# A change to a kernel

A Trainium2 kernel in raw Bass. Each change is traced through the code before it is run; then its result is given, and at the end why.

## The inputs

From the reference program:

~~~python
kernel_name = 'mk_seq_postln_d1_jaxref_r4_a902ff'
_drawn_inputs = setup_inputs
def setup_inputs(seed: int=0):
    np.random.seed(seed)
    _w = jnp.asarray
    def _L0_attn_setup():
        import jax, jax.numpy as jnp
        import numpy as np
        DIM = 256
        N_HEADS = 16
        HEAD_DIM = DIM // N_HEADS
        SCALE = HEAD_DIM ** (-0.5)
        key = jax.random.key(seed)
        k1, k2, k3 = jax.random.split(key, 3)
        x = jax.random.normal(k1, (4, 512, DIM), dtype=jnp.float32)
        w_qkv = jax.random.normal(k2, (DIM, 3 * DIM), dtype=jnp.float32) * DIM ** (-0.5)
        w_proj = jax.random.normal(k3, (DIM, DIM), dtype=jnp.float32) * DIM ** (-0.5)
        b_proj = jnp.zeros((DIM,), dtype=jnp.float32)
        return {'x': x, 'w_qkv': w_qkv, 'w_proj': w_proj, 'b_proj': b_proj}
    _L0_attn_in = _L0_attn_setup()
    def _L0_ffn_setup():
        import jax, jax.numpy as jnp
        import numpy as np
        B, C, D = (2, 512, 256)
        I = 512
        E, K = (8, 2)
        CF = 1.25
        key = jax.random.key(seed)
        k1, k2, k3, k4 = jax.random.split(key, 4)
        scale = 0.02
        return {'hidden_states': jax.random.normal(k1, (B, C, D), jnp.float32), 'Wg': jax.random.normal(k2, (E, D), jnp.float32) * scale, 'W1': jax.random.normal(k3, (E, D, 2 * I), jnp.float32) * scale, 'W2': jax.random.normal(k4, (E, I, D), jnp.float32) * scale}
    _L0_ffn_in = _L0_ffn_setup()
    _d = {'L0_attn_x': _L0_attn_in['x'], 'L0_attn_w_qkv': _L0_attn_in['w_qkv'], 'L0_attn_w_proj': _L0_attn_in['w_proj'], 'L0_attn_b_proj': _L0_attn_in['b_proj'], 'L0_ffn_Wg': _L0_ffn_in['Wg'], 'L0_ffn_W1': _L0_ffn_in['W1'], 'L0_ffn_W2': _L0_ffn_in['W2']}
    _x0 = _d['L0_attn_x']
    _d['L0_attn_x'] = jax.random.normal(jax.random.fold_in(jax.random.key(seed), 1), (32, 512, 256), dtype=_x0.dtype)
    del _x0
    return _d
def setup_inputs(seed=0):
    import zlib
    import numpy as np
    out = dict(_drawn_inputs(seed))
    spreads = {'L0_attn_b_proj': (0.0, 0.1)}
    factors = {'L0_ffn_Wg': 3.652, 'L0_ffn_W1': 3.188, 'L0_ffn_W2': 3.181}
    for name, (base, spread) in spreads.items():
        noise = np.random.default_rng([zlib.crc32(name.encode()), seed]).standard_normal(out[name].shape)
        drawn = base * np.exp(spread * noise) if base else spread * noise
        out[name] = jnp.asarray(drawn.astype(out[name].dtype))
    for name, factor in factors.items():
        out[name] = (out[name] * factor).astype(out[name].dtype)
    return out
~~~

## The kernel

This version passes the check below. Parts that the changes do not touch are left out, as marked.

~~~python
from contextlib import ExitStack
import concourse.bass as bass
from concourse import mybir
P = 128
TILES = 4
SEQ = P * TILES
DIM = 256
KT = DIM // P
HEADS = 16
HD = DIM // HEADS
GROUPS = 4
HG = HEADS // GROUPS
GP = HG * HD
TERMS = 3
STACK = TERMS * HD
AUG = 2
HALF = P // 2
PAIRS = HG // 2
UNITS = HG * TILES
ALL = GROUPS * UNITS
RING = 8
ROWS = 3
EXPERTS = 8
# ... lines 24 to 26 left out
SCALE = HD ** -0.5
EPS = 1e-5
ROW = DIM + 4
C_ID, C_DIFF, C_G1, C_E0 = DIM, DIM + 1, DIM + 2, DIM + 3
COL = 32
FAR = 1 << 20
F32 = mybir.dt.float32
F32R = mybir.dt.float32r
BF16 = mybir.dt.bfloat16
U32 = mybir.dt.uint32
ALU = mybir.AluOpType
ACT = mybir.ActivationFunctionType
# ... lines 39 to 59 stand in the diff
    for step_ in order_:
        if isinstance(step_, int):
            STEPS.append(("pair", c_ // TILES, HG * (c_ % TILES) + step_))
        else:
            STEPS.append(("values" if step_ == "pv" else "round", c_, step_))
NAMES = [step_[2] for step_ in STEPS if step_[0] == "round"]
OFFSETS = {"xT": 1, "qk": 1, "v": 1, "turn": -1, "oT": -1, "proj": -1, "peak": 0,
# ... lines 67 to 73 stand in the diff
PIECES = [piece_ for n_ in NAMES for piece_ in pieces_of(n_)]
BY_DVE = [piece_ for piece_ in PIECES if piece_[0].rstrip("0123") in BY_DVE_KINDS]
BY_ACT = [piece_ for piece_ in PIECES if piece_ not in BY_DVE]
BANKS = 7
TURNS = []
for kind_, where_, which_ in STEPS:
    if kind_ == "pair":
        TURNS += [("rows", where_ * UNITS + which_), ("cols", where_ * UNITS + which_)]
    elif kind_ == "round":
        TURNS += [("round", piece_) for piece_ in pieces_of(which_)]
PLACE = {turn: i for i, turn in enumerate(TURNS)}
# ... lines 85 to 93 left out
def wait_emptied(engine, s_free, by_and_value):
    by, value = by_and_value
    wait(engine, s_free[by], value)
class Iteration:
    def __init__(self, pair, odd, n_seq, filling=False):
# ... lines 99 to 101 left out
        self.odd = odd % 2
        self.known = isinstance(pair, int)
        self.n_seq = n_seq
    def on(self, offset):
        return not self.known or 0 <= self.b + offset < self.n_seq
    def counted(self, last, shift, items, offset):
        total = 0
        for c in range(-1, self.b + shift + 1):
            for item in items:
                total += 0 <= c + offset(item) < self.n_seq
                if c == self.b + shift and item == last:
# ... lines 113 to 116 left out
    def emptied(self, name, shift=0, piece=-1):
        last = pieces_of(name)[piece]
        by = int(last in BY_DVE)
        return by, self.counted(last, shift, BY_DVE if by else BY_ACT, lambda piece: OFFSET[piece[0]])
    def pairs(self, offset):
        return (self.pair + (self.odd + offset) // 2) * 16 + 16
    def bank(self, turn):
        return (self.b * len(TURNS) + PLACE[turn]) % BANKS
    def before(self, turn):
        i, ago = PLACE[turn] - BANKS, 0
        while True:
            if i < 0:
                i, ago = i + len(TURNS), ago + 1
            kind, which = TURNS[i]
# ... lines 131 to 162 left out
def attention(nc, x, w_qkv, w_proj, b_proj, w_gate, x1_dram, table, stacks, probs, weights):
    n_seq = x.shape[0]
    cap = table.shape[0] // EXPERTS
    per = cap // SEQ
    assert cap % SEQ == 0 and per % 2 == 0 and per <= n_seq - 2
# ... lines 168 to 170 left out
    with ExitStack() as ctx:
        def sb(name, shape, dt=F32):
            return ctx.enter_context(nc.sbuf_tensor(name, shape, dt))
# ... lines 174 to 177 left out
        ps = [psum(f"ps{i}", [P, SEQ]) for i in range(BANKS)]
        ps_pv = psum("ps_pv", [P, SEQ])
        ident = sb("ident", [P, P])
        before = sb("before", [P, P], BF16)
# ... lines 182 to 184 left out
        w_in = sb("w_in", [P, KT, 3 * DIM])
        w_qk_hi = sb("w_qk_hi", [P, KT, 4, P], F32R)
        w_qk_lo = sb("w_qk_lo", [P, KT, 4, P], F32R)
        w_v_hi = sb("w_v_hi", [P, KT, DIM], F32R)
        w_v_lo = sb("w_v_lo", [P, KT, DIM], F32R)
        w_out = sb("w_out", [P, KT, DIM])
        bias = sb("bias", [P, DIM])
        gate_rows = sb("gate_rows", [EXPERTS, DIM])
        gate_t = sb("gate_t", [P, KT, COL])
        blank = sb("blank", [P, TILES, ROW])
        xs = [sb(f"xs{i}", [P, TILES, DIM]) for i in range(2)]
        xb = [sb(f"xb{i}", [P, TILES, DIM]) for i in range(2)]
        x_t = sb("x_t", [P, KT, SEQ])
        x_t_hi = sb("x_t_hi", [P, KT, SEQ], F32R)
        x_t_lo = sb("x_t_lo", [P, KT, SEQ], F32R)
        qk = [sb(f"qk{i}", [P, 2, SEQ]) for i in range(2)]
        v_part = sb("v_part", [P, SEQ])
        qk_hi = [sb(f"qk_hi{i}", [P, 4, SEQ], F32R) for i in range(2)]
        qk_lo = [sb(f"qk_lo{i}", [P, 4, SEQ], F32R) for i in range(2)]
        v = [sb(f"v{i}", [P, TILES, HEADS, HD + 1]) for i in range(2)]
        q_stack, k_stack = stacks[:GROUPS], stacks[GROUPS:]
        peak = [sb(f"peak{i}", [P, UNITS]) for i in range(2)]
# ... lines 207 to 214 stand in the diff
        stats = sb("stats", [P, TILES, 6])
        mv = sb("mv", [P, TILES, 2])
        var_eps = sb("var_eps", [P, TILES])
        rstd = sb("rstd", [P, TILES])
        row = [sb(f"row{i}", [P, TILES, ROW]) for i in range(2)]
        x1_t = sb("x1_t", [P, KT, SEQ])
        logit_t = sb("logit_t", [P, SEQ // 2])
        logit = sb("logit", [P, TILES, EXPERTS])
# ... lines 223 to 262 left out
        s_free = [sem("s_free_act"), sem("s_free_dve")]
        s_xhi, s_xlo = sem("s_xhi"), sem("s_xlo")
        s_hi, s_lo = sem("s_hi"), sem("s_lo")
        s_qk, s_v = sem("s_qk"), sem("s_v")
        s_rsum, s_o = sem("s_rsum"), sem("s_o")
# ... lines 268 to 283 left out
        def _(sp):
            sp.dma_start(xs[0][:].rearrange("p t c -> p (t c)"), x_rows[0]).then_inc(s_x[0], 16)
            sp.dma_start(w_in[:], w_qkv.rearrange("(k p) n -> p k n", p=P)).then_inc(s_weights, 16)
            sp.dma_start(w_out[:], w_proj.rearrange("(k p) n -> p k n", p=P)).then_inc(s_weights, 16)
            sp.dma_start(gate_rows[:], w_gate).then_inc(s_weights, 16)
            sp.dma_start(bias[:], b_proj.rearrange("(a n) -> a n", a=1).to_broadcast([P, DIM])).then_inc(s_weights, 16)
            sp.dma_start(xs[1][:].rearrange("p t c -> p (t c)"), x_rows[1]).then_inc(s_x[1], 16)
            def body(it):
                b = it.b
                for s in range(4):
                    g, off = (s + 1) % 4, 0 if s < 3 else 1
                    if it.on(off):
                        wait(sp, s_cols, (b + (off - 1)) * 64 + (UNITS * (g + 1)))
# ... lines 297 to 303 left out
                        for half_ in range(2):
                            part = slice(first + half_ * (GP // 2), first + (half_ + 1) * (GP // 2))
                            for r, (a, c) in enumerate([(hi, hi), (lo, hi), (hi, lo)]):
                                rows = slice(HALF * half_ + HD * r, HALF * half_ + HD * (r + 1))
                                sp.dma_start(q_stack[g][rows].bitcast(F32), a[part, m, :].bitcast(F32)).then_inc(s_stack[g], 16)
                                sp.dma_start(k_stack[g][rows].bitcast(F32), c[part, 2 + m, :].bitcast(F32)).then_inc(s_stack[g], 16)
                    g, off = (s - 1) % 4, 0 if s > 0 else -1
                    if it.on(off):
                        wait_emptied(sp, s_free, it.emptied(f"peak{g}"))
                        for half_ in range(2):
                            rows = slice(HALF * half_ + STACK, HALF * half_ + STACK + AUG)
                            sp.dma_start(q_stack[g][rows].bitcast(F32),
                                         peak_rows[g % 2][half_ * UNITS:(half_ + 1) * UNITS]).then_inc(s_aug[g], 16)
                    if s == 0 and it.on(-2):
                        wait(sp, s_x1, (b - 1) * TILES)
                        settle(sp, s_waited_sp)
                        sp.dma_start(x1_rows[b - 2], row[it.odd][:, :, 0:DIM]).then_inc(s_y, 16)
                    if s == 3 and it.on(2) and not (it.known and b < 0):
                        wait(sp, s_xb, b + 1)
                        settle(sp, s_waited_sp)
                        if it.on(0):
                            sp.wait_ge(s_full, it.full("xT", -1))
                            settle(sp, s_waited_sp)
                        sp.dma_start(xs[it.odd][:].rearrange("p t c -> p (t c)"), x_rows[b + 2]).then_inc(s_x[it.odd], 16)
                    if s == 3 and it.known and b == n_seq:
                        sp.wait_ge(s_pv, n_seq * UNITS)
# ... lines 330 to 340 left out
        def _(pool):
            pool.memset(ident[:], 0.0).then_inc(s_const, 1)
# ... lines 343 to 351 left out
            pool.affine_select(out=ident[:], in_=ident[:], compare_op=ALU.not_equal, fill=1.0, base=0,
# ... lines 353 to 357 left out
            for g in range(GROUPS):
                for half_ in range(2):
                    rows = slice(HALF * half_ + 32, HALF * half_ + HALF)
                    if g + half_ == 0:
                        pool.wait_ge(s_blank, 2)
                    else:
                        pool.wait_ge(s_pad, 2 * g + half_)
                    pool.memset(k_stack[g][rows].bitcast(F32), 1.0).then_inc(s_pad, 1)
            pool.wait_ge(s_pad, 2 * GROUPS)
# ... lines 367 to 372 stand in the diff
                        pool.tensor_copy(x_t_hi[:, n, :], x_t[:, n, :]).then_inc(s_xhi, 1)
                        pool.wait_ge(s_xhi, (b + 1) * KT + (n + 1))
                        pool.tensor_tensor(x_t_lo[:, n, :], x_t[:, n, :], x_t_hi[:, n, :].bitcast(F32),
# ... lines 376 to 381 stand in the diff
                        pool.tensor_copy(qk_hi[par][:, n, :], qk[n % 2][:, 0]).then_inc(s_hi, 1)
                        pool.wait_ge(s_hi, (b + 1) * 4 + (n + 1))
                        pool.tensor_tensor(qk_lo[par][:, n, :], qk[n % 2][:, 0], qk_hi[par][:, n, :].bitcast(F32),
                                           ALU.subtract).then_inc(s_lo, 1)
                if it.on(-2):
                    pool.wait_ge(s_slot, b - 1)
                    pool.wait_ge(s_fill, (b - 1) * (16 * EXPERTS) if it.filling else 16 * EXPERTS * per)
                    settle(pool, s_waited_pool)
                    for k in range(TOPK):
                        for t in range(TILES):
                            c = k * TILES + t
                            pool.indirect_dma_start(
                                table, bass.IndirectOffsetOnAxis(ap=slot[:, c:c + 1], axis=0), row[it.odd][:, t, :], None,
                                bounds_check=table.shape[0] - 1, oob_is_err=False).then_inc(s_scatter, 16)
                if it.on(-1):
                    pool.wait_ge(s_bn, 8 * b)
                    settle(pool, s_waited_pool)
                    pool.tensor_scalar(var_eps[:], mv[:, :, 1], EPS, None, ALU.add).then_inc(s_pool, 1)
                    pool.wait_ge(s_pool, 2 * b - 1)
                    pool.tensor_tensor(rstd[:], var_eps[:], half[:], ALU.pow).then_inc(s_pool, 1)
                    pool.wait_ge(s_pool, 2 * b)
                    wait(pool, s_scatter, (b - 2) * (16 * TOPK * TILES))
                    wait(pool, s_y, (b - 2) * 16)
                    settle(pool, s_waited_pool)
                    for t in range(0 if it.known and b == n_seq else TILES):
# ... lines 407 to 417 stand in the diff
                        wait_emptied(pool, s_free, it.emptied("proj1"))
                    pool.tensor_tensor(xb[(it.odd + 1) % 2][:], xs[1 - it.odd][:],
                                       bias[:].rearrange("p (a c) -> p a c", a=1).to_broadcast([P, TILES, DIM]),
                                       ALU.add).then_inc(s_xb, 1)
            iterations(pool, n_seq, body, per)
            pool.wait_ge(s_scatter, 16 * TOPK * TILES * n_seq)
        @block.tensor
        def _(pe):
            pe.wait_ge(s_weights, 64)
            pe.wait_ge(s_const, 8)
            for k in range(KT):
                last = pe.transpose(ps[0][:, k * EXPERTS:(k + 1) * EXPERTS], gate_rows[:, k * P:(k + 1) * P],
                                    ident[0:EXPERTS, 0:EXPERTS])
            last.then_inc(s_gate, 1)
# ... lines 432 to 434 left out
            def wait_bank(it, turn):
                kind, which, ago = it.before(turn)
                if kind == "rows":
                    wait(pe, s_max, (it.b - ago) * ALL + (which + 1))
                elif kind == "cols":
                    g, off = cols_of(which // UNITS)
                    wait(pe, s_exp, (it.b + (off - ago)) * ALL + (UNITS * g + which % UNITS + 1))
                elif kind == "round":
                    wait_emptied(pe, s_free, it.emptied(which[0], -ago, which[1]))
            def round_(it, name):
                b = it.b
                banks = [ps[it.bank(("round", piece))] for piece in pieces_of(name)]
                ps_m = banks[0]
                for piece in pieces_of(name):
                    wait_bank(it, ("round", piece))
                kind, n = name.rstrip("0123"), int(name[-1]) if name[-1].isdigit() else 0
                def result_of(earlier, shift=0):
                    wait_emptied(pe, s_free, it.emptied(earlier, shift))
                def turn_halves(tiles):
                    for i, tile in enumerate(tiles):
                        for a, bank in enumerate(banks):
                            part = slice(a * HALF, (a + 1) * HALF)
                            last = pe.transpose(bank[0:tile.shape[1], i * HALF:(i + 1) * HALF], tile[part],
                                                ident[part, part])
                    return last
                if kind == "peak":
                    pe.wait_ge(s_parts, (b + OFFSET[name]) * GROUPS + (n + 1))
                    last = pe.transpose(ps_m[0:2 * UNITS, 0:P], peak_parts[n % 2][:].bitcast(F32), ident[:])
                elif kind == "xT":
                    pe.wait_ge(s_x[1 - it.odd], it.pairs(1))
                    last = turn_halves([xs[1 - it.odd][:, t, k * P:(k + 1) * P] for k in range(KT) for t in range(TILES)])
                elif kind == "qk":
                    if n == 0:
                        pe.wait_ge(s_xlo, (b + 1) * KT + KT)
                    for k in range(KT):
                        for p, (w, tok) in enumerate([(w_qk_hi, x_t_hi), (w_qk_hi, x_t_lo), (w_qk_lo, x_t_hi)]):
                            for a, bank in enumerate(banks):
                                part = slice(a * HALF, (a + 1) * HALF)
                                last = pe.matmul(bank[:], w[part, k, n, :], tok[part, k, :], start=k + p == 0,
                                                 stop=(k, p) == (KT - 1, 2))
                elif kind == "v":
                    for t in range(2):
                        tok = slice((2 * n + t) * P, (2 * n + t + 1) * P)
                        for k in range(KT):
                            for p, (xt, w) in enumerate([(x_t_hi, w_v_hi), (x_t_hi, w_v_lo), (x_t_lo, w_v_hi)]):
                                for a, bank in enumerate(banks):
                                    part = slice(a * HALF, (a + 1) * HALF)
                                    last = pe.matmul(bank[:, t * DIM:(t + 1) * DIM], xt[part, k, tok], w[part, k, :],
# ... lines 483 to 489 stand in the diff
                elif kind == "proj":
                    if n == 0:
                        result_of("oT")
# ... lines 493 to 502 stand in the diff
                elif kind == "logit":
                    result_of("x1T")
                    for h in range(2):
                        for k in range(KT):
                            c = COL * (KT * h + k)
                            last = pe.matmul(ps_m[c:c + COL, 0:2 * P].rearrange("p (c q) -> p c q", c=2), gate_t[:, k, :],
                                             x1_t[:, k, :].rearrange("p (c h q) -> p h c q", c=2, h=2)[:, h],
                                             start=True, stop=True)
                elif kind == "logitT":
                    result_of("logit")
                    for c in range(2):
                        last = pe.transpose(ps_m[:, c * P:(c + 1) * P], logit_t[:, c * P:(c + 1) * P], ident[:])
                else:
                    pe.wait_ge(s_route, (b - 2) * ROUTE + COUNTED)
                    pe.matmul(ps_m[:, 0:EXPERTS], before[:], row_count[:], start=True, stop=False)
                    last = pe.matmul(ps_m[:, 0:EXPERTS], ones[:], carry[:], start=False, stop=True)
                last.then_inc(s_full, 1)
            def body(it):
                b = it.b
                def pair(s, j):
                    n = s * UNITS + j
                    if it.on(0):
# ... lines 525 to 528 left out
                        part = slice(HALF * half_, HALF * half_ + STACK)
                        pe.matmul(ps[it.bank(("rows", n))][:], q_stack[s][part, h, t * P:(t + 1) * P],
                                  k_stack[s][part, h, :], start=True, stop=True).then_inc(s_rows, 1)
                    g, off = cols_of(s)
                    if it.on(off):
# ... lines 534 to 536 left out
                        t, h, half_ = j // HG, j % HG // 2, j % 2
                        part = slice(HALF * half_, HALF * half_ + STACK + AUG)
                        pe.matmul(ps[it.bank(("cols", n))][:], k_stack[g][part, h, t * P:(t + 1) * P],
                                  q_stack[g][part, h, :], start=True, stop=True).then_inc(s_cols, 1)
                def values(c):
# ... lines 542 to 544 left out
                    if it.on(off):
                        if t == 0:
                            wait(pe, s_pvout, (b + off) * GROUPS + g)
                            if g == 0:
                                pe.wait_ge(s_v, (b + off) * 2 + 2)
                        pe.wait_ge(s_exp, (b + off) * 64 + (16 * g + HG * (t + 1)))
                        par = (it.odd + off) % 2
                        for h in range(HG):
                            last = pe.matmul(ps_pv[32 * h:32 * h + HD + 1, :], v[par][:, t, HG * g + h, :],
                                             probs[:, (HG * t + h) % RING, :], start=t == 0, stop=t == TILES - 1)
                        last.then_inc(s_pv, 1)
                for kind, where, which in STEPS:
                    if kind == "pair":
                        pair(where, which)
                    elif kind == "values":
                        values(where)
                    elif it.on(OFFSET[which]):
                        round_(it, which)
            iterations(pe, n_seq, body)
        @block.scalar
        def _(act):
            def body(it):
                b = it.b
                def copy_out(out, in_):
                    act.copy(out, in_).then_inc(s_free[0], 1)
                def by_half(x_t, a):
                    return x_t[:].rearrange("p k (t a q) -> p a (k t) q", a=2, q=HALF)[:, a]
                def empty(name):
                    banks = [ps[it.bank(("round", piece))] for piece in pieces_of(name)]
# ... lines 574 to 580 left out
                    elif kind == "xT":
                        wait(act, s_xlo, b * KT + KT)
                    elif kind == "v":
                        wait(act, s_v, (b + 1) * 2 + n)
                    elif kind == "qk":
                        wait(act, s_lo, (b + 1) * 4 + (n - 1))
                    elif kind == "turn":
                        wait(act, s_o, (b + OFFSET[name]) * GROUPS + n)
                    act.wait_ge(s_full, it.full(name))
                    if kind == "peak":
                        copy_out(peak_rows[n % 2][:], banks[0][0:2 * UNITS, 0:P])
                    elif kind == "qk":
                        for a in range(2):
                            copy_out(qk[n % 2][:, a], banks[a][:])
                    elif kind == "v":
                        copy_out(v[(it.odd + 1) % 2][:, 2 * n:2 * n + 2, :, 0:HD],
                                 banks[0][:].rearrange("p (t h d) -> p t h d", t=2, h=HEADS))
# ... lines 598 to 610 stand in the diff
                        if j % HG == 0:
                            wait(act, s_pv, (b + off) * 16 + (4 * g + j // HG - 1))
                        act.wait_ge(s_cols, (b + off) * 64 + (16 * g + j + 1))
                        act.activation(probs[:, j % RING, :], ps[it.bank(("cols", s * UNITS + j))][:], ACT.Exp,
                                       scale=SCALE).then_inc(s_exp, 1)
                def values_out(s):
                    g, off = cols_of(s - 1) if s else (1, -1)
                    if it.on(off):
                        act.wait_ge(s_pv, (b + off) * 16 + (4 * g + 4))
                        before_ = {0: ("turn0", -1), 1: ("turn1", 0), 2: ("turn2", 0), 3: ("turn3", 0)}[s]
                        if (b + off) * 4 + g > 0:
                            act.wait_ge(s_full, it.full(*before_))
                        act.copy(pv[:], ps_pv[:]).then_inc(s_pvout, 1)
                for kind, where, which in STEPS:
                    if kind == "pair":
                        exponential(where, which)
                        if where == 2 and which == 4 and it.on(-2):
                            act.wait_ge(s_route, (b - 2) * ROUTE + LED)
                            act.activation(e_lead[:], lead[:], ACT.Exp).then_inc(s_lead, 1)
                    elif kind == "round":
                        if pieces_of(which)[0] in BY_ACT and it.on(OFFSET[which]):
                            empty(which)
                    elif where % TILES == 0:
                        values_out(where // TILES)
# ... lines 635 to 640 left out
        def _(dve):
            dve.memset(gate_t[:], 0.0).then_inc(s_zero, 1)
            dve.wait_ge(s_weights, 64)
            def split_weights(part):
                for m in range(4):
                    for g in range(2):
                        for k in range(KT):
                            raw = w_in[:, k, m * P + g * GP:m * P + (g + 1) * GP].rearrange("p (h a r) -> p a r h",
                                                                                            h=PAIRS, a=2)
                            cols = slice(g * GP, (g + 1) * GP)
                            part(*[w[:, k, m, cols].rearrange("p (a r h) -> p a r h", a=2, h=PAIRS)
                                   for w in (w_qk_hi, w_qk_lo)], raw)
                return part(w_v_hi[:], w_v_lo[:], w_in[:, :, 2 * DIM:])
# ... lines 654 to 659 left out
            dve.tensor_copy(gate_t[:, :, 0:EXPERTS],
                            ps[0][:, 0:KT * EXPERTS].rearrange("p (k e) -> p k e", k=KT)).then_inc(s_gate, 1)
            for i in range(2):
                dve.memset(v[i][:, :, :, HD:HD + 1], 1.0)
            dve.memset(ps_pv[:], 0.0)
            dve.memset(carry[:], 0.0)
            dve.memset(count[:, 0, :], 0.0).then_inc(s_zero, 1)
            def body(it):
                b = it.b
                def full(name):
                    dve.wait_ge(s_full, it.full(name))
# ... lines 671 to 687 stand in the diff
                    bank = it.bank(("round", (f"proj{n}", 0)))
# ... lines 689 to 700 stand in the diff
                        dve.bn_stats(stats[:, t, :], y[:, t, :]).then_inc(s_bn, 1)
                def aggregates(n):
                    dve.wait_ge(s_bn, (b - 1) * 8 + (4 * n + 2))
                    settle(dve, s_waited_dve)
                    for t in (2 * n, 2 * n + 1):
                        dve.bn_aggr(mv[:, t, :], stats[:, t, :]).then_inc(s_bn, 1)
# ... lines 707 to 712 left out
                def route_top():
                    full("logitT")
                    bank = it.bank(("round", ("logitT", 0)))
                    halves = ps[bank][:, 0:2 * P].rearrange("p (t k e) -> p t e k", t=TILES, k=KT)
                    dve.tensor_reduce(logit[:], halves[:, :, 0:EXPERTS, :], AX.X, ALU.add).then_inc(s_free[1], 1)
                    wait_emptied(dve, s_free, it.emptied("logitT"))
                    settle(dve, s_waited_dve)
                    for t in range(TILES):
                        link(dve.max(top[:, t, :], logit[:, t, :]))
                def route_experts():
                    linked()
                    settle(dve, s_waited_dve)
                    for t in range(TILES):
                        link(dve.max_index(top_i[:, t, :], top[:, t, :], logit[:, t, :]))
                def route_chosen():
                    linked()
                    link(dve.tensor_copy(chosen[:], top_i[:, :, 0:TOPK].rearrange("p t k -> p k t")))
                def route_hot():
                    linked()
                    link(dve.tensor_tensor(
                        hot[:], number[:].rearrange("p (a e) -> p a e", a=1).to_broadcast([P, TOPK * TILES, EXPERTS]),
                        chosen[:].rearrange("p k (t a) -> p (k t) a", a=1).to_broadcast([P, TOPK * TILES, EXPERTS]),
                        ALU.is_equal))
                def route_both():
                    linked()
                    link(dve.tensor_tensor(both[:], hot[:, 0:TILES, :], hot[:, TILES:, :], ALU.add))
                def route_count(t):
                    linked()
                    link(dve.tensor_tensor(count[:, t, :], count[:, t - 1, :], both[:, t - 1, :], ALU.add))
                def route_total():
                    linked()
                    link(dve.tensor_tensor(row_count[:], count[:, TILES - 1, :], both[:, TILES - 1, :], ALU.add))
                    link(dve.tensor_tensor(lead[:], top[:, :, 1], top[:, :, 0], ALU.subtract))
                def route_place():
                    full("place")
                    bank = it.bank(("round", ("place", 0)))
                    base = ps[bank][:, 0:EXPERTS].rearrange("p (a e) -> p a e", a=1).to_broadcast([P, TILES, EXPERTS])
                    dve.tensor_tensor(pos_all[:], count[:], base, ALU.add).then_inc(s_free[1], 1)
                    link(dve.tensor_tensor(carry[:], carry[:], row_count[:], ALU.add))
                def route_own():
                    wait_emptied(dve, s_free, it.emptied("place"))
                    for k in range(TOPK):
                        link(dve.tensor_tensor(hot_pos[:, k * TILES:(k + 1) * TILES, :],
                                               hot[:, k * TILES:(k + 1) * TILES, :], pos_all[:], ALU.mult))
                def route_pos():
                    linked()
                    link(dve.tensor_reduce(pos[:], hot_pos[:], AX.X, ALU.add))
                def route_slots():
                    linked()
                    link(dve.tensor_scalar(over[:], pos[:], float(cap), float(FAR), ALU.is_ge, ALU.mult))
                    link(dve.scalar_tensor_tensor(slot_f[:], chosen[:].rearrange("p k t -> p (k t)"), float(cap),
                                                  pos[:], ALU.mult, ALU.add))
                def route_sum():
# ... lines 766 to 768 left out
                    link(dve.tensor_tensor(slot[:], slot_f[:], over[:], ALU.add))
                def route_gates(n):
                    if n == 0:
                        dve.wait_ge(s_lead, b - 1)
                        link(dve.tensor_scalar(e_sum[:], e_lead[:], 1.0, None, ALU.add))
                        return
                    linked()
                    if n == 1:
                        link(dve.reciprocal(g0[:], e_sum[:]))
                    elif n == 2:
                        link(dve.tensor_tensor(row[it.odd][:, :, C_G1], e_lead[:], g0[:], ALU.mult))
                    else:
                        link(dve.tensor_tensor(row[it.odd][:, :, C_DIFF], g0[:], row[it.odd][:, :, C_G1], ALU.subtract))
                        dve.tensor_copy(row[it.odd][:, :, C_E0], chosen[:, 0, :])
# ... lines 783 to 796 stand in the diff
                        dve.wait_ge(s_rows, b * ALL + (n + 1))
                        if j == 0:
                            wait(dve, s_parts, b * GROUPS + (s - 1))
                        half_, h, t = rows_unit(j)
                        u = (half_ * PAIRS + h) * TILES + t
                        dve.tensor_reduce(peak[s % 2][:, u:u + 1], ps[it.bank(("rows", n))][:], AX.X, ALU.max,
                                          negate=True).then_inc(s_max, 1)
                def peaks(s, part):
                    g, off = (s - 1) % 4, 0 if s > 0 else -1
                    if it.on(off):
                        parts = peak_parts[g % 2][:].rearrange("p (a r u) -> p a r u", a=2, r=AUG)
                        heads = peak[g % 2][:].rearrange("p (a u) -> p a u", a=2)
                        if part == 0:
                            if (b + off, g) >= (0, 2):
                                dve.wait_ge(s_full, it.full(f"peak{(g - 2) % 4}", -1 if g in (0, 3) else 0))
                            dve.wait_ge(s_max, b * ALL + s * UNITS)
# ... lines 813 to 815 left out
                            dve.tensor_tensor(parts[:, :, 1], heads, parts[:, :, 0].bitcast(F32),
                                              ALU.subtract).then_inc(s_parts, 1)
                for kind, where, which in STEPS:
                    if kind == "pair":
                        if (where, which) in route and it.on(-2):
                            route[where, which][0](*route[where, which][1:])
# ... lines 822 to 828 stand in the diff
                    elif kind == "round" and it.on(OFFSET[which]):
                        if which.startswith("proj"):
                            project(int(which[-1]))
                        elif which == "logitT":
                            route_top()
                        elif which == "place":
                            route_place()
                if it.known and b == n_seq:
# ... lines 837 to 839 left out
                    for t in range(TILES):
                        dve.tensor_scalar(row[1 - it.odd][:, t, 0:DIM], y[:, t, :], mv[:, t, 0:1], rstd[:, t:t + 1],
                                          ALU.subtract, ALU.mult).then_inc(s_x1, 1)
            iterations(dve, n_seq, body)
            for i, (raw_w, hi, lo) in enumerate(weights.pieces(0)):
                dve.wait_ge(s_whi, i + 1)
                dve.tensor_tensor(lo, raw_w, hi.bitcast(F32), ALU.subtract).then_inc(s_wlo, 1)
def experts(nc, table, weights, x1_dram):
    cap = table.shape[0] // EXPERTS
    per = cap // SEQ
    n_chunks = EXPERTS * per
    n_tokens = x1_dram.shape[0]
    assert cap % SEQ == 0 and per % 2 == 0 and EXPERTS % 2 == 0 and EXPERTS > 4 and per > 2
    WIDTH = DIM // QUARTERS
    chunk_x = table[:, 0:DIM].rearrange("(n b j) (a c) -> n a j b c", b=SEQ // BLOCK, j=BLOCK, a=QUARTERS)
    chunk_meta = table[:, DIM:ROW].rearrange("(n t p) c -> n p t c", p=P, t=TILES)
    with ExitStack() as ctx:
        def sb(name, shape, dt=F32):
            return ctx.enter_context(nc.sbuf_tensor(name, shape, dt))
# ... lines 859 to 862 left out
        ps_hid = [psum(f"ps_hid{i}", [P, 2, SEQ]) for i in range(2)]
        ps_out = psum("ps_out", [P, TILES, DIM])
        quarters = [sb(f"quarters{i}", [P, SEQ // BLOCK, WIDTH]) for i in range(2)]
        meta_rows = [sb(f"meta_rows{i}", [P, TILES, ROW - DIM]) for i in range(2)]
        turned = sb("turned", [P, KT, SEQ])
        x_hi = [sb(f"x_hi{i}", [P, KT, SEQ], F32R) for i in range(2)]
        x_lo = [sb(f"x_lo{i}", [P, KT, SEQ], F32R) for i in range(2)]
        w1_hi, w1_lo, w2_hi, w2_lo = weights.w1_hi, weights.w1_lo, weights.w2_hi, weights.w2_lo
        act_in = [sb(f"act_in{i}", [P, SEQ]) for i in range(2)]
        hid = [sb(f"hid{i}", [P, SEQ]) for i in range(2)]
        h_hi = [sb(f"h_hi{i}", [P, FT, SEQ], F32R) for i in range(2)]
        h_lo = [sb(f"h_lo{i}", [P, FT, SEQ], F32R) for i in range(2)]
        out = [sb(f"out{i}", [P, TILES, DIM]) for i in range(2)]
# ... lines 876 to 885 left out
        s_xlo = sem("s_xlo")
# ... lines 887 to 946 left out
        def _(pool):
            def add_out(buf, n):
# ... lines 949 to 951 left out
                for t in range(TILES):
                    pool.indirect_dma_start(
                        x1_dram, bass.IndirectOffsetOnAxis(ap=token[buf][:, t:t + 1], axis=0), out[buf][:, t, :], None,
                        bounds_check=n_tokens - 1, oob_is_err=False, compute_op=ALU.add).then_inc(s_add, 16)
# ... lines 956 to 969 left out
        def _(pe):
            def hidden(c, f):
                wait(pe, s_mul, c.n * FT + (f - 1))
                for part in range(2):
                    cols = slice(part * FF + f * P, part * FF + (f + 1) * P)
                    i = 0
                    for k in range(KT):
                        for w, xx in ((w1_hi, x_hi), (w1_lo, x_hi), (w1_hi, x_lo)):
                            last = pe.matmul(ps_hid[f % 2][:, part, :], w[c.par][k][:, cols], xx[c.odd][:, k, :],
                                             start=i == 0, stop=i == 3 * KT - 1)
                            i += 1
                last.then_inc(s_hid, 1)
            def output(par, buf, n):
                wait(pe, s_scaled, n * TILES)
                pe.wait_ge(s_hlo, n * FT + FT)
                for t in range(TILES):
                    i = 0
                    for f in range(FT):
                        for hh, w in ((h_hi, w2_hi), (h_hi, w2_lo), (h_lo, w2_hi)):
                            last = pe.matmul(ps_out[:, t, :], hh[buf][:, f, t * P:(t + 1) * P], w[par][:, f, :],
                                             start=i == 0, stop=i == 3 * FT - 1)
                            i += 1
                last.then_inc(s_out, 1)
            def body(k):
                if k.lead and not k.odd:
                    wait(pe, s_w, k.e * W_PIECES)
                pe.wait_ge(s_xlo, k.n * KT + KT)
# ... lines 997 to 1042 left out
        def _(dve):
            dve.memset(expert_no[:], -1.0).then_inc(s_eno, 1)
            def turn(buf, n, loads):
                dve.wait_ge(s_rows[buf], loads)
                wait(dve, s_xlo, n * KT)
# ... lines 1048 to 1050 left out
            def low_x(buf, n):
                for k in range(KT):
                    dve.wait_ge(s_xhi, n * KT + (k + 1))
                    dve.tensor_tensor(x_lo[buf][:, k, :], turned[:, k, :], x_hi[buf][:, k, :].bitcast(F32),
                                      ALU.subtract).then_inc(s_xlo, 1)
            def product(c, f):
                dve.wait_ge(s_gelu, c.n * FT + (f + 1))
                wait(dve, s_hlo, c.n * FT + (f - 1))
                dve.tensor_tensor(hid[f % 2][:], ps_hid[f % 2][:, 1, :], act_in[f % 2][:],
                                  ALU.mult).then_inc(s_mul, 1)
# ... lines 1061 to 1064 left out
            def meta(c):
                if c.lead and not c.odd:
                    dve.wait_ge(s_eno, c.e + 1)
                    dve.tensor_scalar(expert_no[:], expert_no[:], 1.0, None, ALU.add).then_inc(s_eno, 1)
# ... lines 1069 to 1072 left out
                dve.scalar_tensor_tensor(gate_part[:], r[:, :, C_E0 - DIM], expert_no[:, 0:1], r[:, :, C_DIFF - DIM],
                                         ALU.is_equal, ALU.mult).then_inc(s_gp, 1)
                dve.wait_ge(s_gp, c.n + 1)
                dve.tensor_tensor(gate[c.odd][:], gate_part[:], r[:, :, C_G1 - DIM], ALU.add)
                dve.tensor_copy(token[c.odd][:], r[:].bitcast(U32)[:, :, C_ID - DIM]).then_inc(s_meta, 1)
# ... lines 1078 to 1093 left out
def final_norm(nc, y_dram, out_dram):
# ... lines 1095 to 1098 left out
    with ExitStack() as ctx:
        def sb(name, shape, dt=F32):
            return ctx.enter_context(nc.sbuf_tensor(name, shape, dt))
# ... lines 1102 to 1144 left out
        def _(pool):
            pool.memset(half[:], -0.5).then_inc(s_half, 1)
            pool.wait_ge(s_half, 1)
            def body(i, r, q):
# ... lines 1149 to 1151 left out
                pool.tensor_scalar(var_eps[r][:], mv[r][:, :, 1], EPS, None, ALU.add).then_inc(s_eps, 1)
# ... lines 1153 to 1156 left out
        def _(dve):
            def statistics(i, r, q):
# ... lines 1159 to 1165 left out
            def normalise(i, r, q):
                dve.wait_ge(s_rstd, i + 1)
                wait(dve, s_store[r], q * 16)
                for t in range(TILES):
                    dve.tensor_scalar(z[r][:, t, :], y[r][:, t, :], mv[r][:, t, 0:1], rstd[r][:, t:t + 1],
                                      ALU.subtract, ALU.mult).then_inc(s_norm, 1)
# ... lines 1172 to 1211 left out
~~~

## The check

Each version is built for the chip and then run in the instruction-level simulator with its race detector on. The run must end, and the outputs must be finite and agree with the reference within bounds. A version can fail by a data race, a semaphore race, a deadlock, NaN or inf, wrong values, a read of memory that it has not written, or a refusal by the build. The simulator fills memory that was never written with NaN and refuses most reads of bytes that still belong to an earlier tile.

## Change 1, to the kernel above

~~~diff
--- before.py
+++ after.py
@@ -39,21 +39,21 @@
 AX = mybir.AxisListType
 ORDER = [
     [0, 1, "xT", 2, 3, "pv"],
-    [0, 1, "turn1", 2, 3, "peak3", "pv"],
-    [0, 1, "x1T", 2, 3, "pv"],
-    [0, 1, 2, 3, "logit", "pv"],
-    [0, 1, "qk0", 2, 3, "logitT", "pv"],
-    [0, 1, "turn2", 2, 3, "peak0", "pv"],
+    [0, 1, "logit", 2, 3, "pv"],
+    [0, 1, "turn1", "peak3", 2, 3, "pv"],
+    [0, 1, "v0", 2, 3, "pv"],
+    [0, 1, "qk0", 2, 3, "pv"],
+    [0, 1, "logitT", "peak0", 2, 3, "pv"],
+    [0, 1, "turn2", 2, 3, "pv"],
     [0, 1, "qk1", 2, 3, "pv"],
     [0, 1, "qk2", 2, 3, "pv"],
     [0, 1, "qk3", 2, 3, "place", "pv"],
-    [0, 1, "turn3", 2, 3, "peak1", "pv"],
+    [0, 1, "turn3", "peak1", 2, 3, "pv"],
     [0, 1, "oT", 2, 3, "pv"],
     [0, 1, "proj0", 2, 3, "pv"],
     [0, 1, "proj1", 2, 3, "pv"],
-    [0, 1, "turn0", 2, 3, "peak2", "pv"],
-    [0, 1, "v0", 2, 3, "pv"],
-    [0, 1, "v1", 2, 3, "pv"],
+    [0, 1, "turn0", "peak2", 2, 3, "pv"],
+    [0, 1, "x1T", "v1", 2, 3, "pv"],
 ]
 STEPS = []
 for c_, order_ in enumerate(ORDER):
@@ -67,7 +67,7 @@
            "x1T": -2, "logit": -2, "logitT": -2, "place": -2}
 OFFSET = {n: OFFSETS[n.rstrip("0123")] for n in NAMES}
 OFFSET["turn0"], OFFSET["peak3"] = 0, -1
-HALVED = ("xT", "x1T", "oT", "turn", "qk", "v", "proj")
+HALVED = ("xT", "x1T", "oT", "qk", "v")
 BY_DVE_KINDS = ("proj", "place", "logitT")
 def pieces_of(name):
     return [(name, i) for i in range(2 if name.rstrip("0123") in HALVED else 1)]
@@ -207,8 +207,8 @@
         peak_parts = [sb(f"peak_parts{i}", [P, 2 * UNITS], F32R) for i in range(2)]
         peak_rows = [sb(f"peak_rows{i}", [2 * UNITS, P]) for i in range(2)]
         pv = sb("pv", [P, SEQ])
-        pv_t = sb("pv_t", [P, 2, TILES * HALF])
-        rsum = sb("rsum", [P, 2, UNITS // 2])
+        pv_t = sb("pv_t", [P, SEQ])
+        rsum = sb("rsum", [P, UNITS])
         o = sb("o", [P, TILES, DIM])
         o_t = sb("o_t", [P, KT, SEQ])
         y = sb("y", [P, TILES, DIM])
@@ -367,6 +367,11 @@
             pool.wait_ge(s_weights, 64)
             def body(it):
                 b = it.b
+                def add_values(n):
+                    wait_emptied(pool, s_free, it.emptied(f"v{n}"))
+                    values = v[(it.odd + 1) % 2][:, 2 * n:2 * n + 2, :, 0:HD]
+                    pool.tensor_tensor(values, values, v_part[:].rearrange("p (t h d) -> p t h d", t=2, h=HEADS),
+                                       ALU.add).then_inc(s_v, 1)
                 if it.on(1):
                     for n in range(KT):
                         wait_emptied(pool, s_free, it.emptied("xT"))
@@ -376,6 +381,8 @@
                                            ALU.subtract).then_inc(s_xlo, 1)
                     par = (it.odd + 1) % 2
                     for n in range(4):
+                        if n == 1:
+                            add_values(0)
                         wait_emptied(pool, s_free, it.emptied(f"qk{n}"))
                         pool.tensor_tensor(qk[n % 2][:, 0], qk[n % 2][:, 0], qk[n % 2][:, 1], ALU.add).then_inc(s_qk, 1)
                         pool.wait_ge(s_qk, (b + 1) * 4 + (n + 1))
@@ -407,11 +414,7 @@
                         pool.tensor_scalar(row[1 - it.odd][:, t, 0:DIM], y[:, t, :], mv[:, t, 0:1], rstd[:, t:t + 1],
                                            ALU.subtract, ALU.mult).then_inc(s_x1, 1)
                 if it.on(1):
-                    for n in range(2):
-                        wait_emptied(pool, s_free, it.emptied(f"v{n}"))
-                        values = v[(it.odd + 1) % 2][:, 2 * n:2 * n + 2, :, 0:HD]
-                        pool.tensor_tensor(values, values, v_part[:].rearrange("p (t h d) -> p t h d", t=2, h=HEADS),
-                                           ALU.add).then_inc(s_v, 1)
+                    add_values(1)
                 if it.on(1):
                     pool.wait_ge(s_x[1 - it.odd], it.pairs(1))
                     if it.on(-1):
@@ -483,7 +486,8 @@
                                                      start=k + p == 0, stop=(k, p) == (KT - 1, 2))
                 elif kind == "turn":
                     pe.wait_ge(s_pvout, (b + OFFSET[name]) * GROUPS + (n + 1))
-                    last = turn_halves([pv[:, t * P:(t + 1) * P] for t in range(TILES)])
+                    for t in range(TILES):
+                        last = pe.transpose(ps_m[:, t * P:(t + 1) * P], pv[:, t * P:(t + 1) * P], ident[:])
                 elif kind == "oT":
                     pe.wait_ge(s_o, (b + OFFSET["oT"]) * GROUPS + GROUPS)
                     last = turn_halves([o[:, t, k * P:(k + 1) * P] for k in range(KT) for t in range(TILES)])
@@ -493,10 +497,8 @@
                     for t in range(2):
                         tok = slice((2 * n + t) * P, (2 * n + t + 1) * P)
                         for k in range(KT):
-                            for a, bank in enumerate(banks):
-                                part = slice(a * HALF, (a + 1) * HALF)
-                                last = pe.matmul(bank[:, t * DIM:(t + 1) * DIM], o_t[part, k, tok], w_out[part, k, :],
-                                                 start=k == 0, stop=k == KT - 1)
+                            last = pe.matmul(ps_m[:, t * DIM:(t + 1) * DIM], o_t[:, k, tok], w_out[:, k, :],
+                                             start=k == 0, stop=k == KT - 1)
                 elif kind == "x1T":
                     pe.wait_ge(s_x1, (b - 1) * TILES)
                     last = turn_halves([row[it.odd][:, t, k * P:(k + 1) * P] for k in range(KT) for t in range(TILES)])
@@ -598,13 +600,12 @@
                         copy_out(v_part[:], banks[1][:])
                     elif kind == "logit":
                         copy_out(logit_t[:], banks[0][:, 0:2 * P])
+                    elif kind == "turn":
+                        copy_out(pv_t[:], banks[0][:])
                     else:
                         for a in range(2):
-                            if kind == "turn":
-                                copy_out(pv_t[:, a], banks[a][:, 0:TILES * HALF])
-                            else:
-                                copy_out(by_half({"xT": x_t, "x1T": x1_t, "oT": o_t}[kind], a),
-                                         banks[a][:].rearrange("p (i q) -> p i q", q=HALF))
+                            copy_out(by_half({"xT": x_t, "x1T": x1_t, "oT": o_t}[kind], a),
+                                     banks[a][:].rearrange("p (i q) -> p i q", q=HALF))
                 def exponential(s, j):
                     g, off = cols_of(s)
                     if it.on(off):
@@ -671,17 +672,13 @@
                 def turn(name, g):
                     beta = b + OFFSET[name]
                     dve.wait_ge(s_free[0], it.emptied(name)[1])
-                    sums = pv_t[:].rearrange("p a (u d) -> p a u d", d=32)
-                    dve.reciprocal(rsum[:], sums[:, :, :, HD]).then_inc(s_rsum, 1)
+                    dve.reciprocal(rsum[:], pv_t[:].rearrange("p (u d) -> p u d", d=32)[:, :, HD]).then_inc(s_rsum, 1)
                     dve.wait_ge(s_rsum, beta * GROUPS + (g + 1))
-                    for a in range(2):
-                        part = slice(g * GP + a * (GP // 2), g * GP + (a + 1) * (GP // 2))
-                        last = dve.tensor_tensor(
-                            o[:, :, part].rearrange("p t (h d) -> p t h d", h=2),
-                            pv_t[:, a].rearrange("p (t h d) -> p t h d", t=TILES, h=2)[:, :, :, 0:HD],
-                            rsum[:, a].rearrange("p (t h e) -> p t h e", t=TILES, e=1).to_broadcast([P, TILES, 2, HD]),
-                            ALU.mult)
-                    last.then_inc(s_o, 1)
+                    dve.tensor_tensor(
+                        o[:, :, g * GP:(g + 1) * GP].rearrange("p t (h d) -> p t h d", h=HG),
+                        pv_t[:].rearrange("p (t h d) -> p t h d", t=TILES, h=HG)[:, :, :, 0:HD],
+                        rsum[:].rearrange("p (t h a) -> p t h a", t=TILES, a=1).to_broadcast([P, TILES, HG, HD]),
+                        ALU.mult).then_inc(s_o, 1)
                 def project(n):
                     beta = b - 1
                     full(f"proj{n}")
@@ -689,12 +686,8 @@
                     tt = slice(2 * n, 2 * n + 2)
                     if n == 0:
                         wait(dve, s_x1, beta * TILES)
-                    other = it.bank(("round", (f"proj{n}", 1)))
                     dve.tensor_tensor(y[:, tt, :], ps[bank][:].rearrange("p (t c) -> p t c", t=2),
                                       xb[(it.odd + 1) % 2][:, tt, :], ALU.add).then_inc(s_free[1], 1)
-                    wait_emptied(dve, s_free, it.emptied(f"proj{n}", 0, 0))
-                    dve.tensor_tensor(y[:, tt, :], ps[other][:].rearrange("p (t c) -> p t c", t=2),
-                                      y[:, tt, :], ALU.add).then_inc(s_free[1], 1)
                 def statistics(n):
                     wait_emptied(dve, s_free, it.emptied(f"proj{n}"))
                     for t in (2 * n, 2 * n + 1):
@@ -783,14 +776,13 @@
                         link(dve.tensor_copy(row[it.odd][:].bitcast(U32)[:, :, C_ID], token[:]))
                         linked()
                         dve.tensor_scalar(token[:], token[:], float(SEQ), None, ALU.add).then_inc(s_slot, 1)
-                norm = {(3, 2): (statistics, 0), (3, 3): (aggregates, 0),
-                        (3, 6): (statistics, 1), (3, 7): (aggregates, 1)}
-                route = {(1, 6): (route_experts,), (1, 7): (route_chosen,), (1, 9): (route_hot,),
-                         (1, 10): (route_both,), (1, 11): (route_count, 1), (1, 13): (route_count, 2),
-                         (1, 14): (route_count, 3), (1, 15): (route_total,),
-                         (2, 6): (route_own,), (2, 7): (route_pos,), (2, 9): (route_slots,), (2, 10): (route_sum,),
-                         (2, 11): (route_gates, 0), (2, 13): (route_gates, 1), (2, 14): (route_gates, 2),
-                         (2, 15): (route_gates, 3)}
+                norm = {(3, 4): (statistics, 0), (3, 5): (aggregates, 0),
+                        (3, 8): (statistics, 1), (3, 9): (aggregates, 1)}
+                route = {(1, 9): (route_experts,), (1, 10): (route_chosen,), (1, 11): (route_hot,),
+                         (1, 12): (route_both,), (1, 13): (route_count, 1), (1, 14): (route_count, 2),
+                         (1, 15): (route_count, 3), (2, 1): (route_total,), (2, 9): (route_own,), (2, 10): (route_pos,),
+                         (2, 11): (route_slots,), (2, 12): (route_sum,), (2, 13): (route_gates, 0),
+                         (2, 14): (route_gates, 1), (2, 15): (route_gates, 2), (3, 1): (route_gates, 3)}
                 def reduction(s, j):
                     if it.on(0):
                         n = s * UNITS + j
@@ -822,7 +814,7 @@
                         reduction(where, which)
                         if which in (1, 2):
                             peaks(where, which - 1)
-                        if which == 7 and it.on(-1 if where < 3 else 0):
+                        if which == 11 and it.on(-1 if where < 3 else 0):
                             turn(f"turn{(where + 1) % 4}", (where + 1) % 4)
                         if (where, which) in norm and it.on(-1):
                             norm[where, which][0](norm[where, which][1])
~~~

### Trace

1. The diff, hunk by hunk.
   - `ORDER`: logit goes from chunk 3 to 1, x1T from 2 to 15, v0 from 14 to 3, qk0 stays at 4, and logitT, turns, peaks, qk1..3, place, oT and proj each shift by about one. `NAMES`, `TURNS`, bank numbers and the `s_free`/`s_full` counts follow.
   - `HALVED` loses "turn" and "proj", so each takes one bank.
   - `pv_t` and `rsum` become flat: [128, 512] and [128, 16].
   - Pool: `add_values(n)` replaces the v loop. Call 0 comes after qk0's work and before qk1's; call 1 keeps the old place. It touches `v`, `v_part`, `s_v`.
   - PE: turn becomes four 128x128 transposes, and proj contracts over all 128 partitions.
   - ACT: one copy for turn.
   - DVE: turn does one reciprocal and one multiply, project does one add, and `norm`, `route` and the turn index move.

2. The flattened turn. `pe.transpose(ps_m[:, t * P:(t + 1) * P], pv[:, t * P:(t + 1) * P], ident[:])` fills 4 x 128 = 512 fp32, which is 2 KiB, one bank. Row 32h+d of `pv` lands in column t*128+32h+d, so "(u d)" with d=32 has u=4t+h and the row sum at d=16. `rsum` holds 16 values, viewed as t=4, h=4, and the output columns g*64+(h d) match. `copy_out` increments `s_free[0]` once, and `pieces_of("turn1")` now has one piece. Values, shapes and counts agree.

3. The flattened proj. `o_t[:, k, tok]` is [128, 128] and `w_out[:, k, :]` is [128, 256]. Two t and 256 columns again make 512 fp32 in one bank. The second DVE add went together with its increment and its wait, and one piece remains in `BY_DVE`. Statistics 0 at (3, 4) follows proj0 (chunk 12, after pair 1), and statistics 1 at (3, 8) follows proj1 (chunk 13). `aggregates` still sees `s_bn` at 2 and then 6 within the sequence. This closes.

4. The moved v0: does anything make the PE wait for its inputs? Its operands are `x_t_hi` and `x_t_lo`, written by Pool with `pool.tensor_copy(x_t_hi[:, n, :], ...).then_inc(s_xhi, 1)` and the subtraction that increments `s_xlo`. In `round_` the printed PE wait on `s_xlo` is `if n == 0: pe.wait_ge(s_xlo, (b + 1) * KT + KT)`, inside `kind == "qk"`. The "v" branch starts directly with `for t in range(2):` and has no wait. Before the change qk0 (chunk 4) preceded v0 (chunk 14) on the PE queue, so qk0's wait covered v0. Now v0 is chunk 3 and qk0 is chunk 4.

5. Does another wait supply that order? Before the branch, `round_` runs `wait_bank` for each piece, which concerns only the last user of the PSUM bank. The turns up to v0 are: chunk 0 at 0..9 with xT at 4, 5; chunk 1 at 10..18 with logit at 14; chunk 2 at 19..28 with turn1 at 23 and peak3 at 24; chunk 3 with pairs at 29..32 and v0 at 33 and 34. Seven turns back are 26 and 27, which are cols and rows turns. Their waits are on `s_exp` and `s_max`, incremented by ACT and DVE. Neither engine waits on this `s_xlo` for them: ACT's own wait in `empty("xT")` is `b * KT + KT`, one sequence earlier.

6. The first trip, b=-1. `on(1)` is true, while pairs, turn1, peak3 and logit are off, since they need sequence -1 or lower. The PE issues xT (transposes of `xs[0]` once `s_x[0]` reaches 16) and then v0. ACT must first copy two xT banks into `x_t`; Pool then copies and subtracts for k=0 and 1, bringing `s_xlo` to 2. The cols and rows turns seven back are off at this b, so they give no wait. Nothing printed keeps v0's matmuls from reading `x_t_hi` and `x_t_lo` before or while Pool writes them. The engines synchronise only through semaphores, as the Trainium skill's architecture page states. So Pool's writes and the PE's reads of the same SBUF bytes are unordered. On the likely schedule the bytes are still unwritten, that is NaN, which is a second symptom of the same missing edge. In later trips v0 would read the previous sequence's `x_t` halves or half-written ones.

7. The second effect of v0's move: is `v[(it.odd + 1) % 2]` still in use? At b=1 v0 fills `v[0]`, tiles 0 and 1, for sequence 2. The PE's `values` for off=-1 reads `par = (odd - 1) % 2`, also `v[0]`. By `values_out` and the turn offsets, groups 2 and 3 of sequence 0 are taken in quarters 0 and 1 of body 1. Group 3 reads tiles 0 and 1 at chunk 4 or later, after v0's chunk 3. The ACT copy precedes those reads through `s_exp`, so the data is overwritten. Pool's `add_values(0)` has no order against them at all, because the PE waits on `s_v` only when g == 0. That is another race, plus wrong data.

8. x1T and logit. OFFSETS gives both -2, and logit begins with `result_of("x1T")`, shift 0. In body b=2 that target counts x1T of body 2, but x1T is now chunk 15 and logit chunk 1 on the same PE queue. ACT follows the same STEPS order and stands at logit's `s_full`, so `s_free[0]` cannot reach the target. The body would stall for ever at b=2. The end of `counted` is left out, but the printed loop runs through c == b up to the named piece.

9. The remaining places. `add_values(0)` follows qk0's Pool work, and v0's banks are emptied before qk0's, so Pool itself does not block there. ACT's `wait(act, s_v, (b + 1) * 2 + n)` for v1 is met by `add_values(0)`, and for v0 by the previous body's `add_values(1)`. In `route`, logitT lies at chunk 5 (after (1, 5)) and `route_experts` at (1, 9); place lies at chunk 9 (after (2, 5)), `route_total` at (2, 1) before it and `route_own` at (2, 9) after it. The sequence order holds.

10. Weighing. Three faults follow from the new ORDER: `x_t_hi`/`x_t_lo` read by v0 with no wait on `s_xlo` at b=-1, the early reuse of `v[0]` at b=1, and the x1T/logit cycle at b=2. The first is met at once, on every schedule, as an unordered Pool write and PE read. The forecast is therefore a data race reported first; NaN from the unwritten bytes and the later hang are the rival symptoms.

Verdict before the run: it fails with a data race (chance of passing: 2 in 100).

### Result

The version read memory that it had not written, or went out of bounds.

~~~text
RuntimeError: Attempt to read data for sbuf tensor x_t_hi (id: 36) accessed memory that's uninitialized
~~~

## Trying a fix

Steps 4 to 6 found it: the unwritten `x_t_hi` is `v0` reading ahead of `qk0`'s `s_xlo` wait. A repair needs `qk0` first; `v0` at chunk 7 also clears step 7's `v` reuse. Step 8's `x1T`/`logit` cycle needs offset -1, shift -1 and matching row and count.

~~~diff
--- before.py
+++ after.py
@@ -42,9 +42,9 @@
     [0, 1, "logit", 2, 3, "pv"],
     [0, 1, "turn1", "peak3", 2, 3, "pv"],
-    [0, 1, "v0", 2, 3, "pv"],
     [0, 1, "qk0", 2, 3, "pv"],
+    [0, 1, "qk1", 2, 3, "pv"],
     [0, 1, "logitT", "peak0", 2, 3, "pv"],
     [0, 1, "turn2", 2, 3, "pv"],
-    [0, 1, "qk1", 2, 3, "pv"],
+    [0, 1, "v0", 2, 3, "pv"],
     [0, 1, "qk2", 2, 3, "pv"],
     [0, 1, "qk3", 2, 3, "place", "pv"],
@@ -65,5 +65,5 @@
 NAMES = [step_[2] for step_ in STEPS if step_[0] == "round"]
 OFFSETS = {"xT": 1, "qk": 1, "v": 1, "turn": -1, "oT": -1, "proj": -1, "peak": 0,
-           "x1T": -2, "logit": -2, "logitT": -2, "place": -2}
+           "x1T": -1, "logit": -2, "logitT": -2, "place": -2}
 OFFSET = {n: OFFSETS[n.rstrip("0123")] for n in NAMES}
 OFFSET["turn0"], OFFSET["peak3"] = 0, -1
@@ -382,5 +382,5 @@
                     par = (it.odd + 1) % 2
                     for n in range(4):
-                        if n == 1:
+                        if n == 2:
                             add_values(0)
                         wait_emptied(pool, s_free, it.emptied(f"qk{n}"))
@@ -501,8 +501,8 @@
                                              start=k == 0, stop=k == KT - 1)
                 elif kind == "x1T":
-                    pe.wait_ge(s_x1, (b - 1) * TILES)
-                    last = turn_halves([row[it.odd][:, t, k * P:(k + 1) * P] for k in range(KT) for t in range(TILES)])
+                    pe.wait_ge(s_x1, b * TILES)
+                    last = turn_halves([row[1 - it.odd][:, t, k * P:(k + 1) * P] for k in range(KT) for t in range(TILES)])
                 elif kind == "logit":
-                    result_of("x1T")
+                    result_of("x1T", -1)
                     for h in range(2):
                         for k in range(KT):
~~~

`qk0` waits for `s_xlo` before `v0`, and `v0` now follows the PE's last reads of tiles 0 and 1 by group 3. Pool adds `v0` between `qk1` and `qk2`, matching the queues. `x1T` runs one body before `logit`. The bank pattern keeps its shape. The remaining risk is a left-out line that assumes offset -2 for `x1T`, or a hidden cycle at the last body, where DVE writes the rows after its steps. A pass is more likely than not. Chance of passing: 77 in 100.

The patched version passed the check.

The run confirms that the patched order passes, not each hunk alone; the patched version was not run on a chip. It cures the read and gives up v0's chunk 3. "A repair needs `qk0` first" is false: an `s_xlo` wait in the "v" branch would order it too, and that branch still has none. Step 8's cycle also did not need "offset -1": x1T ahead of logit would do. That v0 "now follows" group 3's reads rests on left-out lines.

## Why change 1 failed

The PE queue is in order, so a wait in one round's branch covers only the rounds behind it. Before the change qk0 came ten chunks ahead of v0, and its wait on `s_xlo` protected v0's operands as well.

A chip could be harmed too. The architecture page of the Trainium skill says engines run in parallel and synchronise only through semaphores, so v0 could multiply stale or half-written bytes. The deciding rule comes from that page and the code.

The trace in hindsight. Steps 4 to 6 reached the cause. Step 10 chose the wrong symptom: "a data race reported first". Step 6 had already said that the bytes are "still unwritten", and the check's text lists a read of unwritten memory as a failure of its own. At b=-1 no earlier write exists, so the read itself is refused. Step 6 is right that the bytes hold NaN, but calling that "a second symptom" assumed that the read would go through.

Step 9 puts place "after (2, 5)", which is false: in chunk 9, `[0, 1, "qk3", 2, 3, "place", "pv"]`, qk3 follows (2, 5) and place follows (2, 7). Since `route_own` stands at (2, 9), its conclusion holds.

The faults of steps 7 and 8 were never shown by a run, since the first fault ended the run. The patched version removes what each rests on. v0 is at chunk 7, likely behind group 3's reads of its tiles, and ACT's copy waits for v0's `s_full`. x1T at chunk 15 now serves the logit of the next body.

To carry over. When a round moves ahead of another on one engine's queue, check whether the wait for its operands stands in its own branch or only in the round it overtook; if on the first trip a matmul, like v0's here, then reads a buffer that is still unwritten at that point of the run, forecast the unwritten read rather than the race.
